# A change to a kernel

A Trainium2 kernel in raw Bass. Each change is traced through the code before it is run; then its result is given, and at the end why.

## The inputs

The reference program's inputs, by name, type and shape:

~~~text
L0_attn_x: float32 [2, 2048, 256]
L0_attn_Wq: float32 [2, 128, 256]
L0_attn_Wk: float32 [128, 256]
L0_attn_Wv: float32 [128, 256]
L0_attn_Wo: float32 [256, 256]
L0_ffn_Wg: float32 [256, 8]
L0_ffn_bg: float32 [8]
L0_ffn_Wt: float32 [256, 1]
L0_ffn_bt: float32 [1]
L0_ffn_W1: float32 [8, 256, 1024]
L0_ffn_b1: float32 [8, 1024]
L0_ffn_W2: float32 [8, 1024, 256]
L0_ffn_b2: float32 [8, 256]
L0_c: float32 [2, 256]
L0_wmod: float32 [256, 1536]
~~~

## The kernel

This version passes the check below. Parts that the changes do not touch are left out, as marked.

~~~python
from contextlib import ExitStack
import concourse.bass as bass
from concourse import mybir
F32 = mybir.dt.float32
F32R = mybir.dt.float32r
ALU = mybir.AluOpType
ACT = mybir.ActivationFunctionType
AX_X = mybir.AxisListType.X
P = 128
B, T, D = 2, 2048, 256
HS, NH = 128, 2
E, FF = 8, 1024
KD = D // P
NT = T // P
TILES = B * NT
FT = FF // P
UNIT = 4
UTOK = UNIT * P
UNITS = TILES // UNIT
QKV = (NH + 2) * HS
ROT = (NH + 1) * HS
SCALE = float(HS) ** -0.5
EPS = 1e-5
XS = 6
PT_SLOTS = 3
NG = E + 1
MAX_THRESHOLD = 0.125
GT = NT // 2
WO_STEPS = 7
G1_STEPS, G2_STEPS = 2, 12
PAIRS = 2
FS = FT // 2
GROUPS = B * E * PAIRS * FS
SLOTS = 4
RING = 5
SPLIT_STEPS = 12
def ok(t):
    return 0 <= t < NT
def groups_of(t):
    return (t + 2) // 2
def blocks_of(t, g):
    return range(2 * g, min(2 * g + 2, t + 1))
def chunks_of(t):
    return t // 4 + 1
def stages_by_kind():
    kinds = {k: [(k, t, 0) for t in range(NT)] for k in ("hT", "qkv", "rope", "rotT", "O", "Y", "gate")}
    kinds.update({k: [(k, s, 0) for s in range(-3, NT + 2)] for k in ("norm", "rstd", "xn")})
    kinds["wo"] = [("wo", 0, 0)]
    kinds.update({k: [(k, half, 0) for half in range(NT // GT)] for k in ("G1", "G2")})
    kinds["normT"] = [("normT", s, 0) for s in range(-2, NT + 3)]
    for k in ("S", "M", "E"):
        kinds[k] = [(k, t, 4 * h + c) for t in range(NT) for h in range(NH) for c in range(chunks_of(t))]
    kinds["N"] = [("N", t, h) for t in range(NT) for h in range(NH)]
    for k in ("T", "PV"):
        kinds[k] = [(k, t, g) for t in range(NT) for g in range(groups_of(t))]
    return kinds
STAGES = stages_by_kind()
AT = {stage: n + 1 for stages in STAGES.values() for n, stage in enumerate(stages)}
TOTAL = {kind: len(stages) for kind, stages in STAGES.items()}
def parts_of(stage):
# ... lines 61 to 63 left out
    if kind == "S":
        was = t if head else t - 1
        after = [("rotT", t, 0, "DVE")]
        if ok(was) and chunk < chunks_of(was):
            after.append(("E", was, (1 - head) * 4 + chunk, "ACT"))
        return [("PE", 1.25 * w + 53 * (chunk == chunks_of(t) - 1), after)]
# ... lines 70 to 122 left out
        before = [("hT", t + 1, 0, "POOL")]
# ... lines 124 to 127 left out
PATIENCE = {
# ... lines 129 to 135 left out
PASS_ON = 220
def order_stages(patience):
# ... lines 138 to 148 left out
    while heads:
        best = None
        for (engine, kind), i in heads.items():
            stage, length, after = queues[engine, kind][i]
            if engine == "PE" and kind in ("T", "normT"):
                bank = f"T{turn % 2}"
            elif engine == "PE" and kind in ("qkv", "Y", "rotT"):
                bank = "M"
            else:
                bank = None
            if bank and last_in[bank]:
                after = after + [(*last_in[bank], reader[last_in[bank][0]])]
            if kind == "T" and engine in ("PE", "ACT") and i >= PT_SLOTS:
                after = after + [(*STAGES["PV"][i - PT_SLOTS], "PE")]
            if any(x not in ends for x in after):
                continue
            start = max([free[engine]] + [ends[x] + (PASS_ON if x[3] != engine else 60) for x in after
                                          if not (engine == "PE" and kind == "T" and x[0] == "PV")])
            rank = (start + patience[engine].get(kind, 0), start)
            if best is None or rank < best[0]:
# ... lines 169 to 179 left out
ORDER, _ = order_stages(PATIENCE)
def turns(kinds, banks):
    bank, before, last = {}, {}, [None] * banks
    for n, stage in enumerate(stage for stage in ORDER["PE"] if stage[0] in kinds):
        bank[stage], before[stage] = n % banks, last[n % banks]
        last[n % banks] = stage
    return bank, before
T_BANK, T_BEFORE = turns(("T", "normT"), 2)
_, M_BEFORE = turns(("qkv", "Y", "rotT"), 1)
def adaln_block(nc, x, wqkvT, woT, wgt, bgt, w1, b1, w2, b2, c, wmod, cos, sin, ident, mask, out):
    xf = x.rearrange("b (t p) d -> p (b t) d", p=P)
    of = out.rearrange("b (t p) d -> p (b t) d", p=P)
    x1_dram = nc.dram_tensor("x1_scratch", [P, TILES, D], F32).ap()
    gT_dram = nc.dram_tensor("gates_scratch", [B, NT * E, P], F32).ap()
    outer = ExitStack()
    with outer:
        def sem(name):
            return outer.enter_context(nc.semaphore(name))
        def psum(name, shape):
            return outer.enter_context(nc.psum_tensor(name, shape, F32))
        def keep(name, shape, dt=F32):
            return outer.enter_context(nc.sbuf_tensor(name, shape, dt))
# ... lines 202 to 204 left out
        m_ps = psum("m_ps", [P, 512])
        h2f = keep("h2f", [P, B, PAIRS, KD, 2 * UTOK])
        w1_raw = keep("w1_raw", [P, 2, KD, 2 * P])
        w2_raw = keep("w2_raw", [P, 2, 2, D])
# ... lines 209 to 249 left out
        pe_prod, pe_down, pe_y = sem("pe_prod"), sem("pe_down"), sem("pe_y")
        act_p1, act_g, act_hi = sem("act_p1"), sem("act_g"), sem("act_hi")
        dve_u2, dve_u3, dve_c22 = sem("dve_u2"), sem("dve_u3"), sem("dve_c22")
        dve_c21, dve_c12, dve_lo = sem("dve_c21"), sem("dve_c12"), sem("dve_lo")
        dve_evict, pool_acc = sem("dve_evict"), sem("pool_acc")
        pe_turn, dve_turn, pool_out = sem("pe_turn"), sem("dve_turn"), sem("pool_out")
        pe_fin, dve_fin, pool_fin, dve_out = sem("pe_fin"), sem("dve_fin"), sem("pool_fin"), sem("dve_out")
        l_x1 = [sem(f"l_x1_{i}") for i in range(4)]
        s_out = [sem(f"s_out{i}") for i in range(4)]
        def load_weights(eng, q):
            e, f = q // FS % E, q % FS
            eng.dma_start(w1_raw[:, q % 2, :, :], w1[e].rearrange("(k p) n -> p k n", p=P)[
                :, :, f * 2 * P:(f + 1) * 2 * P]).then_inc(l_raw[q % 2], 16)
            eng.dma_start(w2_raw[:, q % 2, :, :], w2[e, f * 2 * P:(f + 1) * 2 * P, :].rearrange(
                "(i p) n -> p i n", p=P)).then_inc(l_raw[q % 2], 16)
        def split_weights(pool, q, hi, lo, both):
# ... lines 266 to 268 left out
            if q > 0:
                pool.wait_ge(pool_split, first)
            nc.gpsimd.tensor_tensor(w_sums[:, 0, :], a[:, 0, 1, :], a[:, 1, 1, :], ALU.add).then_inc(pool_split, 1)
            nc.gpsimd.tensor_tensor(w_sums[:, 2, :], a[:, 0, 0, :], a[:, 0, 1, :],
                                    ALU.subtract).then_inc(pool_split, 1)
            nc.gpsimd.tensor_copy(hi[:, 0, :], a[:, 0, 0, :]).then_inc(pool_split, 1)
            nc.gpsimd.tensor_copy(hi[:, 1:3, :], a[:, 1, :, :]).then_inc(pool_split, 1)
            pool.wait_ge(pool_split, first + 1)
            nc.gpsimd.tensor_tensor(w_sums[:, 1, :], w_sums[:, 0, :], a[:, 0, 0, :],
                                    ALU.subtract).then_inc(pool_split, 1)
            nc.gpsimd.tensor_copy(both[:, :, 0, :], w2_raw[:, q % 2, :, :]).then_inc(pool_split, 1)
            pool.wait_ge(pool_split, first + 5)
            nc.gpsimd.tensor_tensor(w_sums[:, 3, :], a[:, 1, 0, :], w_sums[:, 1, :],
                                    ALU.subtract).then_inc(pool_split, 1)
            nc.gpsimd.tensor_tensor(lo[:, 0, :], a[:, 0, 0, :], hi[:, 0, :].bitcast(F32),
                                    ALU.subtract).then_inc(pool_split, 1)
            nc.gpsimd.tensor_tensor(lo[:, 1:3, :], a[:, 1, :, :], hi[:, 1:3, :].bitcast(F32),
                                    ALU.subtract).then_inc(pool_split, 1)
            pool.wait_ge(pool_split, first + 7)
            nc.gpsimd.tensor_copy(hi[:, 3:7, :], w_sums[:]).then_inc(pool_split, 1)
            nc.gpsimd.tensor_tensor(both[:, :, 1, :], w2_raw[:, q % 2, :, :], both[:, :, 0, :].bitcast(F32),
                                    ALU.subtract).then_inc(pool_split, 1)
            pool.wait_ge(pool_split, first + 10)
            nc.gpsimd.tensor_tensor(lo[:, 3:7, :], w_sums[:], hi[:, 3:7, :].bitcast(F32),
                                    ALU.subtract).then_inc(pool_split, 1)
        def wait_alone(eng, *waits):
            waits = [(w, v if isinstance(v, int) else eng.to_reg(v)) for w, v in waits]
            eng.wait_ge(l_ident, 16)
            for w in waits:
                eng.wait_ge(*w)
        attention = ExitStack()
        with attention:
            def sb(name, shape, dt=F32):
                return attention.enter_context(nc.sbuf_tensor(name, shape, dt))
# ... lines 303 to 326 left out
            def h2_cols(b, t):
                return h2f[:, b, t // 8, :, t % 8 * P:(t % 8 + 1) * P]
# ... lines 329 to 338 left out
            def done(sem_, b, kind, t, g=0, times=1, minus=0):
                return (sem_, b * (TOTAL[kind] * times) + AT[kind, t, g] * times - minus)
            def batch_end(eng, b):
                wait_alone(eng, (act_hf, (b + 1) * TOTAL["normT"]),
                           (dve_G2, b * (NT // GT * G2_STEPS) + NT // GT * G2_STEPS),
                           (dve_x1, b * NT + NT))
            attention_block = ExitStack()
            block = attention_block.enter_context(nc.Block())
            def free_after(n):
                return max(t for t in range(NT) if t % XS == n % XS)
# ... lines 349 to 385 left out
            def x_loaded(b, t):
                per = len(range(t % XS, NT, XS))
                return s_x[t % XS], b * (per * 16) + (t // XS + 1) * 16
            @block.tensor
            def _(pe):
# ... lines 391 to 408 left out
                def m_bank_free(b, stage):
                    was = M_BEFORE[stage]
                    if was:
                        reader = {"qkv": act_V, "Y": dve_x1, "rotT": dve_rot}[was[0]]
                        pe.wait_ge(*done(reader, b, *was))
                def t_bank_free(b, stage):
                    was = T_BEFORE[stage]
                    if was:
                        pe.wait_ge(*done(dve_T if was[0] == "T" else act_hf, b, *was))
                for b in range(B):
                    for stage in ORDER["PE"]:
                        kind, t, g = stage
                        if kind == "S":
# ... lines 422 to 425 left out
                            was = t if h else t - 1
                            if ok(was) and chunk < chunks_of(was):
                                pe.wait_ge(*done(act_E, b, "E", was, (1 - h) * 4 + chunk))
                            w = min(512, (t + 1) * P - chunk * 512)
                            keys = slice(chunk * 512, chunk * 512 + w)
                            diag = chunk == chunks_of(t) - 1
                            q1, q2 = (q[:, t % 2, h * P:(h + 1) * P] for q in (q_hi, q_lo))
# ... lines 433 to 449 left out
                        elif kind == "PV":
# ... lines 451 to 460 left out
                            for j in blocks_of(t, g):
                                r = slice((j % 2) * NH * P, (j % 2 + 1) * NH * P)
                                nc.tensor.matmul(o, v_hi[:, j, :], pT_hi[:, slot, r], start=(j == 0), stop=False)
                                nc.tensor.matmul(o, v_hi[:, j, :], pT_lo[:, slot, r], start=False, stop=False)
# ... lines 465 to 602 left out
            def _(dve):
                made = [0]
                def step(ins):
                    made[0] += 1
                    ins.then_inc(s_pre_d, 1)
                    dve.wait_ge(s_pre_d, made[0])
# ... lines 609 to 626 left out
                for b in range(B):
                    nc.vector.tensor_copy(mod_b[:].unsqueeze(1), mod_cols[:, b:b + 1, :, :]).then_inc(s_batch, 1)
                    for kind, t, g in ORDER["DVE"]:
# ... lines 630 to 653 left out
                        elif kind == "gate":
# ... lines 655 to 657 left out
                            nc.vector.tensor_tensor(logits[:, t, :], o_ps[:, NH * P:NH * P + NG], bgt_sb[:],
                                                    ALU.add).then_inc(dve_logits, 1)
                        elif kind == "G1":
                            made = lambda n: dve.wait_ge(*done(dve_G1, b, "G1", t, 0, G1_STEPS, G1_STEPS - n))
                            tiles = slice(t * GT, (t + 1) * GT)
                            dve.wait_ge(*done(dve_logits, b, "gate", t * GT + GT - 1))
                            if t > 0:
# ... lines 665 to 669 left out
                        elif kind == "G2":
                            def step(ins, n):
                                ins.then_inc(dve_G2, 1)
                                dve.wait_ge(*done(dve_G2, b, "G2", t, 0, G2_STEPS, G2_STEPS - n))
# ... lines 674 to 684 left out
                            step(nc.vector.scalar_tensor_tensor(row_b[:], row_a[:], 0.0, row_a[:],
                                                                ALU.is_equal, ALU.add), 10)
                            step(nc.vector.reciprocal(thr_b[:], row_b[:]), 11)
                            nc.vector.tensor_tensor(gates[:, b * NT + t * GT:b * NT + (t + 1) * GT, :], weights[:],
                                                    wide(thr_b), ALU.mult).then_inc(dve_G2, 1)
                        elif kind == "rope":
# ... lines 691 to 698 left out
                            nc.vector.tensor_tensor(turned(rot, 1), turned(rot_c, 1), turned(rot_s, 0),
                                                    ALU.add).then_inc(dve_odd, 1)
                        elif kind == "rotT":
                            dve.wait_ge(*done(act_rot, b, "rotT", t, 0, 2))
# ... lines 703 to 707 left out
                        elif kind == "Y":
# ... lines 709 to 716 left out
                            nc.vector.scalar_tensor_tensor(y0_sb[:], m_ps[:, 0:D], rsums[:, 0:1], x_sb[:, t % XS, :],
                                                           ALU.mult, ALU.add).then_inc(dve_y0, 1)
                            dve.wait_ge(*done(dve_y0, b, "Y", t))
                            if t >= 2:
                                dve.wait_ge(*done(dve_xn, b, "xn", t))
                            dve.wait_ge(s_st[t % 2], b * (NT // 2 * 16) + t // 2 * 16 + 16)
                            nc.vector.scalar_tensor_tensor(x1_sb[:, t % 2, :], m_ps[:, D:2 * D], rsums[:, 1:2],
                                                           y0_sb[:], ALU.mult, ALU.add).then_inc(dve_x1, 1)
                        elif kind == "norm":
                            s = t
# ... lines 727 to 741 left out
                            def step(ins, n):
                                ins.then_inc(dve_wo, 1)
                                dve.wait_ge(*done(dve_wo, b, "wo", 0, 0, WO_STEPS, WO_STEPS - n))
# ... lines 745 to 768 left out
                    batch_end(dve, b)
            @block.gpsimd
            def _(pool):
                pool.wait_ge(l_wqkv, 16)
                nc.gpsimd.tensor_copy(wqkv_hi[:], wqkv_raw).then_inc(s_pre_p, 1)
                pool.wait_ge(s_pre_p, 1)
                nc.gpsimd.tensor_tensor(wqkv_lo[:], wqkv_raw, wqkv_hi[:].bitcast(F32),
                                        ALU.subtract).then_inc(s_pre_p, 1)
                pool.wait_ge(s_pre_p, 2)
                for b in range(B):
                    for kind, t, g in ORDER["POOL"]:
                        if kind == "hT":
                            pool.wait_ge(*done(act_hT, b, "hT", t))
                            nc.gpsimd.tensor_tensor(hT_lo[:], hf[:], hT_hi[:].bitcast(F32),
                                                    ALU.subtract).then_inc(pool_hT, 1)
                        elif kind == "qkv":
                            pool.wait_ge(*done(act_V, b, "qkv", t))
                            nc.gpsimd.tensor_tensor(v_lo[:, t, :], qkv[:, ROT:QKV], v_hi[:, t, :].bitcast(F32),
                                                    ALU.subtract).then_inc(pool_V, 1)
                        elif kind == "rope":
                            half = lambda a: a[:, 0:ROT].rearrange("p (n i) -> p n i", i=HS // 2)
                            if t == 0:
                                pool.wait_ge(l_cos, 16)
# ... lines 792 to 795 left out
                            for to, table, made in ((rot_c, cos_sb, pool_cos), (rot_s, sin_sb, pool_sin)):
                                nc.gpsimd.tensor_tensor(half(to), half(qkv),
                                                        table[:, t:t + 1, :].broadcast_to(
                                                            [P, 2 * (NH + 1), HS // 2]),
                                                        ALU.mult).then_inc(made, 1)
                        elif kind == "norm":
                            wait_alone(pool, done(dve_norm, b, "norm", t))
                            nc.gpsimd.tensor_scalar(var_eps[:], mv[:, :, 1], EPS, None, ALU.add).then_inc(pool_var, 1)
                        elif kind == "rstd":
                            made = lambda n: done(pool_ln, b, "rstd", t, 0, 4, 4 - n)
                            pool.wait_ge(*done(act_rstd, b, "norm", t))
                            nc.gpsimd.tensor_tensor(rs1[:], rs0[:], rs0[:], ALU.mult).then_inc(pool_ln, 1)
                            pool.wait_ge(*made(1))
                            nc.gpsimd.tensor_tensor(rs2[:], rs1[:], var_eps[:], ALU.mult).then_inc(pool_ln, 1)
                            wait_alone(pool, made(2))
                            nc.gpsimd.tensor_scalar(rs3[:], rs2[:], -0.5, 1.5, ALU.mult, ALU.add).then_inc(pool_ln, 1)
                            pool.wait_ge(*made(3))
                            if t > -3:
                                pool.wait_ge(*done(dve_xn, b, "xn", t - 1))
                            nc.gpsimd.tensor_tensor(rstd[:], rs0[:], rs3[:], ALU.mult).then_inc(pool_ln, 1)
                        if b == B - 1 and kind == "rstd" and t in (NT - 2, NT - 1):
                            q = t - (NT - 2)
                            split_weights(pool, q, w1_hi[q], w1_lo[q], w2_both[q])
# ... lines 819 to 821 left out
        with mixture:
            def mx(name, shape, dt=F32):
                return mixture.enter_context(nc.sbuf_tensor(name, shape, dt))
            t_hi = [mx(f"t_hi{i}", [P, 7, UTOK], F32R) for i in range(PAIRS)]
            t_lo = [mx(f"t_lo{i}", [P, 7, UTOK], F32R) for i in range(PAIRS)]
            for i in range(2, SLOTS):
                w1_hi.append(mx(f"w1_hi{i}", [P, 7, P], F32R))
                w1_lo.append(mx(f"w1_lo{i}", [P, 7, P], F32R))
                w2_both.append(mx(f"w2_both{i}", [P, 2, 2, D], F32R))
            h_hi, h_lo = mx("h_hi", [P, RING, UTOK], F32R), mx("h_lo", [P, RING, UTOK], F32R)
            g_sb = mx("g_sb", [P, 2, UTOK])
            p1_u3, u2 = mx("p1_u3", [P, UTOK]), mx("u2", [P, UTOK])
            c_sb = mx("c_sb", [P, 2, UTOK])
            b2_cols = mx("b2_cols", [P, E, KD])
            g_rows = mx("g_rows", [P, 2 * UTOK])
            y_sb = mx("y_sb", [P, 2, KD, UTOK])
            o_sb = mx("o_sb", [P, 2 * D])
            t_sums = mx("t_sums", [P, 4, UTOK])
            slabs = [t_sums[:, 2 * i:2 * i + 2, :].rearrange("p k n -> p (k n)").rearrange(
                "p (t d) -> p t d", d=D) for i in range(2)] + [
# ... lines 842 to 844 left out
            def acc_of(b, p, u):
                return h2f[:, b, p, :, u * UTOK:(u + 1) * UTOK]
            def parts(n):
                return n // (E * PAIRS * FS), n // (PAIRS * FS) % E, n // FS % PAIRS, n % FS
            def slice_of(n):
                return n // (PAIRS * FS) * FS + n % FS
            A11, A12, A22, S1, S2, S3, S4 = range(7)
            B11, B21, B22, T1, T2, T3, T4 = range(7)
            MADE = ("c11", "c22", "c21", "c12")
            USED = ("c11", "c21", "c22", "c12")
            WHERE = {"c11": (0, 0), "c12": (0, 1), "c21": (1, 0), "c22": (1, 1)}
            def made(n, block):
                return n * 4 + MADE.index(block)
            def used(n, block):
                return n * 4 + USED.index(block)
            def adds_before(r, u):
                return 2 * (r - PAIRS * (1 + r // (E * PAIRS))) + u
            LAST = B * E * PAIRS - 1
            TURNS = ([(0, p, i) for p in range(PAIRS) for i in range(FS)]
                     + [(1, p, i) for p in (1, 0) for i in range(FS)])
            PARTIAL_FROM = GROUPS - 7
            TURN_AT = {}
            for k in range(16):
                TURN_AT[PARTIAL_FROM + k - 8 if k >= 8 else (E + 1) * PAIRS * FS + k] = k
            def turn_source(k):
                b, p, i = TURNS[k]
                r = LAST - PAIRS if (b, p) == (1, 1) else (b * E + E - 1) * PAIRS + p
                return b, p, i // 2, i % 2, r
            def slab_of(k):
                b, p, i = TURNS[k]
                v = (b * PAIRS + p) * 2 + i // 2
                return v, slabs[v % 4].rearrange("p t d -> p (t d)")[:, i % 2 * 2 * D:(i % 2 + 1) * 2 * D]
            with nc.Block() as block:
                @block.sync
                def _(sp):
                    sp.dma_start(b2_cols[:], b2.rearrange("e (k p) -> p e k", p=P), allow_slow_non_contiguous=True).then_inc(l_b2, 16)
                    def load_gates(r):
                        b, e, p = parts(r * FS)[0:3]
                        if r > 0:
                            sp.wait_ge(dve_evict, r * 4)
                        sp.dma_start(g_rows[:].rearrange("p (t n) -> p t n", n=P),
                                     gT_dram[b].rearrange("(t e) n -> e t n", e=E)[
                                         e, p * 2 * UNIT:(p + 1) * 2 * UNIT, :].partition_broadcast(
                                             P)).then_inc(l_g, 16)
                    def load_x1(v):
                        sp.dma_start(slabs[v % 4], x1_dram[:, v * UNIT:(v + 1) * UNIT, :]).then_inc(l_x1[v % 4], 16)
                    def store(v):
                        sp.wait_ge(pool_out, 2 * v + 2 if v < 4 else 2 * v + 6)
                        sp.dma_start(of[:, v * UNIT:(v + 1) * UNIT, :], slabs[v % 4]).then_inc(s_out[v % 4], 16)
                    def store_then_load(v):
                        store(v)
                        sp.wait_ge(s_out[v % 4], 16)
                        load_x1(v + 4)
                    for q in range(2, B * E * FS):
                        if q == FS:
# ... lines 900 to 903 left out
                            load_gates(0)
                        if q >= 6 and q % FS == 2:
                            load_gates((q - 6) // FS * 2 + 1)
                        sp.wait_ge(pool_split, (q - 1) * SPLIT_STEPS)
                        load_weights(sp, q)
                        if q >= 9 and q % FS == 1:
                            load_gates((q - 9) // FS * 2 + 2)
                        if q == E * FS + 5:
# ... lines 912 to 920 left out
                        if q in (E * FS + 10, E * FS + 11):
                            store_then_load(q - E * FS - 8)
                    for r in (LAST - 1, LAST):
                        load_gates(r)
                    for v in (4, 5):
# ... lines 926 to 934 left out
                def _(pe):
                    def product(n, bank, a, b_, start, stop):
                        p, slot = parts(n)[2], slice_of(n) % SLOTS
                        hi, lo = w1_hi[slot][:, a, :], w1_lo[slot][:, a, :]
                        nc.tensor.matmul(bank, hi, t_hi[p][:, b_, :], start=start, stop=False, skip_group_check=True)
                        nc.tensor.matmul(bank, hi, t_lo[p][:, b_, :], start=False, stop=False, skip_group_check=True)
                        nc.tensor.matmul(bank, lo, t_hi[p][:, b_, :], start=False, stop=stop,
                                         skip_group_check=True).then_inc(pe_prod, 1)
                    def tokens_ready(n, b_):
                        b, e, p, f = parts(n)
                        if e > 0 or f > 0:
                            return
                        if b == 0 and p == 0:
                            if b_ in (B11, B21, B22):
                                pe.wait_ge(t_raw, (B11, B21, B22).index(b_) + 1)
                            else:
                                pe.wait_ge(t_low, (T2, T3, T1, T4).index(b_) + 1)
                        else:
                            pe.wait_ge(pool_tlo, (2 * b + p) * 3)
                            pe.wait_ge(dve_tlo, (2 * b + p) * 4)
                    def down(n, name):
                        b, e, p, fs = parts(n)
                        f, u = WHERE[name]
                        slot, ring = slice_of(n) % SLOTS, made(n, name) % RING
                        first = fs == 0 and name in ("c11", "c22")
                        last = fs == FS - 1 and name in ("c21", "c12")
                        before = n // FS - 1
                        pe.wait_ge(dve_lo, made(n, name) + 1)
                        for k in range(KD):
                            if first and before >= 0:
                                pe.wait_ge(dve_evict, before * 4 + u * 2 + k + 1)
                            elif first and u == 1:
                                pe.wait_ge(dve_gT, 1)
                            w_hi, w_lo = (w2_both[slot][:, f, i, k * P:(k + 1) * P] for i in range(2))
# ... lines 969 to 971 left out
                            done_ = nc.tensor.matmul(o, w_hi, h_lo[:, ring, :], start=False, stop=last,
                                                     skip_group_check=True)
                            if last and k == 0:
                                done_.then_inc(pe_y, 1)
                        done_.then_inc(pe_down, 1)
                    def turned(source, bank, tiles, made_by):
                        for i, t in enumerate(tiles):
                            for k in range(KD):
                                last = nc.tensor.transpose(bank[:, i * D + k * P:i * D + (k + 1) * P],
                                                           source[:, k, t * P:(t + 1) * P], ident_sb[:])
                        last.then_inc(made_by, 1)
                    def turn(n):
                        k = TURN_AT[n]
                        b, p, u, half, r = turn_source(k)
                        pe.wait_ge(dve_u2, min(n + 1, GROUPS))
                        pe.wait_ge(pool_acc, adds_before(r, u) + 1)
                        turned(acc_of(b, p, u), bank_b, (2 * half, 2 * half + 1), pe_turn)
                    for b in range(B):
                        last = nc.tensor.transpose(m_ps[:, b * P:(b + 1) * P],
# ... lines 991 to 993 left out
                    for n in range(GROUPS + 1):
# ... lines 995 to 1037 left out
                        else:
                            pe.wait_ge(dve_evict, LAST * 4 + 2)
                            for i, bank in enumerate((bank_a, bank_g)):
                                if i == 0:
                                    pe.wait_ge(act_hi, made(GROUPS - 1, "c11") + 1)
                                else:
                                    pe.wait_ge(dve_c21, GROUPS)
                                turned(y_sb[:, 0, :, :], bank, (2 * i, 2 * i + 1), pe_fin)
                        if n > 0:
                            down(n - 1, "c12")
                    pe.wait_ge(dve_evict, LAST * 4 + 4)
                    pe.wait_ge(dve_c12, GROUPS)
                    turned(y_sb[:, 1, :, :], bank_h, (0, 1), pe_fin)
                    pe.wait_ge(dve_turn, len(TURNS))
                    turned(y_sb[:, 1, :, :], bank_b, (2, 3), pe_fin)
                @block.scalar
                def _(act):
                    h = h2f[:, 0, 0, :, :]
                    nc.scalar.activation(t_hi[0][:, B11, :], h[:, 0, 0:UTOK], ACT.Copy).then_inc(t_cast, 1)
                    nc.scalar.activation(t_hi[0][:, B21:B22 + 1, :], h[:, 1, :].rearrange("p (u n) -> p u n", u=2),
                                         ACT.Copy).then_inc(t_cast, 1)
# ... lines 1059 to 1062 left out
                    def hidden(n, name, source):
                        e, f = parts(n)[1], 2 * parts(n)[3] + WHERE[name][0]
                        m = made(n, name)
                        bias = b1_cols[:, e * FT + f:e * FT + f + 1]
                        if m >= 2:
                            act.wait_ge(dve_lo, m - 1)
                        nc.scalar.activation(g_sb[:, m % 2, :], source, ACT.Gelu_apprx_tanh, bias=bias).then_inc(act_g, 1)
                        if m >= RING:
                            before = m - RING
                            act.wait_ge(pe_down, used(before // 4, MADE[before % 4]) + 1)
                        nc.scalar.activation(h_hi[:, m % RING, :], source, ACT.Gelu_apprx_tanh, bias=bias).then_inc(act_hi, 1)
                    def cast_tokens(n):
                        b, e, p, f = parts(n + FS)
                        if n + FS >= GROUPS or e > 0 or f == FS - 1:
                            return
                        k = 2 * b + p - 1
                        x = h2f[:, b, p, :, :]
                        if f == 0:
                            if b > 0:
                                act.wait_ge(pe_prod, 7 * (n + FS - E * PAIRS * FS + (E - 1) * PAIRS * FS + FS))
                            nc.scalar.activation(t_hi[p][:, B11, :], x[:, 0, 0:UTOK], ACT.Copy).then_inc(act_traw, 1)
                            nc.scalar.activation(t_hi[p][:, B21:B22 + 1, :], x[:, 1, :].rearrange(
                                "p (u n) -> p u n", u=2), ACT.Copy).then_inc(act_traw, 1)
                        else:
                            for i, part in enumerate((T1, T3) if f == 1 else (T2, T4)):
                                act.wait_ge(dve_tsum, k * 4 + 2 * f + i - 1)
                                nc.scalar.activation(t_hi[p][:, part, :], t_sums[:, part - T1, :],
                                                     ACT.Copy).then_inc(act_tsum, 1)
                    for n in range(GROUPS):
                        b, e, p, f = parts(n)
                        act.wait_ge(pe_prod, 7 * n + 1)
                        if n > 0:
                            act.wait_ge(dve_c22, n)
                        nc.scalar.activation(p1_u3[:], bank_a, ACT.Copy).then_inc(act_p1, 1)
                        cast_tokens(n)
                        act.wait_ge(pe_prod, 7 * n + 3)
                        hidden(n, "c11", bank_a)
                        act.wait_ge(dve_c22, n + 1)
                        hidden(n, "c22", c_sb[:, 0, :])
                        act.wait_ge(dve_c21, n + 1)
                        hidden(n, "c21", c_sb[:, 1, :])
                        act.wait_ge(dve_c12, n + 1)
                        hidden(n, "c12", c_sb[:, 0, :])
                @block.vector
                def _(dve):
                    h = h2f[:, 0, 0, :, :]
                    t_f32 = lambda part: t_sums[:, part - T1, :]
                    nc.vector.tensor_tensor(t_f32(T1), h[:, 0, UTOK:2 * UTOK], h[:, 0, 0:UTOK],
                                            ALU.subtract).then_inc(t_sum, 1)
                    dve.wait_ge(t_sum, 1)
                    nc.vector.tensor_tensor(t_f32(T2), h[:, 1, UTOK:2 * UTOK], t_f32(T1),
                                            ALU.subtract).then_inc(t_sum, 1)
                    nc.vector.tensor_tensor(t_f32(T3), h[:, 1, UTOK:2 * UTOK], h[:, 0, UTOK:2 * UTOK],
                                            ALU.subtract).then_inc(t_sum, 1)
                    dve.wait_ge(t_sum, 2)
                    nc.vector.tensor_tensor(t_f32(T4), h[:, 1, 0:UTOK], t_f32(T2),
                                            ALU.subtract).then_inc(t_sum, 1)
                    dve.wait_ge(t_sum, 4)
                    for i, part in enumerate((T2, T3, T1, T4)):
                        dve.wait_ge(t_cast, 3 + i)
                        nc.vector.tensor_tensor(t_lo[0][:, part, :], t_f32(part), t_hi[0][:, part, :].bitcast(F32),
                                                ALU.subtract).then_inc(t_low, 1)
                    dve.wait_ge(pe_gT, 1)
                    nc.vector.tensor_copy(o_sb[:, 0:B * P], m_ps[:, 0:B * P]).then_inc(dve_gT, 1)
                    def low(n, name):
                        m = made(n, name)
                        dve.wait_ge(act_g, m + 1)
                        dve.wait_ge(act_hi, m + 1)
                        nc.vector.tensor_tensor(h_lo[:, m % RING, :], g_sb[:, m % 2, :], h_hi[:, m % RING, :].bitcast(F32),
                                                ALU.subtract).then_inc(dve_lo, 1)
                    def evict(n, u):
                        b, e, p, f = parts(n)
                        r = n // FS
                        dve.wait_ge(l_g, (r + 1) * 16)
                        if e > 0:
                            if e > 1:
                                dve.wait_ge(pool_acc, adds_before(r - 1, u) + 1)
                        elif b + p == 0:
                            dve.wait_ge(t_cast, 2)
                            dve.wait_ge(t_raw, 3)
                        else:
                            dve.wait_ge(pool_tlo, (2 * b + p) * 3)
                            dve.wait_ge(act_traw, (2 * b + p) * 2)
                        to = acc_of(b, p, u) if e == 0 else y_sb[:, u, :, :]
                        for k in range(KD):
                            if k == 0:
                                dve.wait_ge(pe_y, r * 2 + u + 1)
                            else:
                                dve.wait_ge(pe_down, used(n, "c21" if u == 0 else "c12") + 1)
                            nc.vector.scalar_tensor_tensor(to[:, k, :], y_banks[u][k], b2_cols[:, e, k:k + 1],
                                                           g_rows[:, u * UTOK:(u + 1) * UTOK], ALU.add,
                                                           ALU.mult).then_inc(dve_evict, 1)
                    def scaled(to, bank, b, done_):
                        nc.vector.tensor_tensor(to.rearrange("p (t d) -> p t d", d=D),
                                                bank.rearrange("p (t d) -> p t d", d=D),
                                                out_gates[:, b:b + 1, D:2 * D].broadcast_to([P, 2, D]),
                                                ALU.mult).then_inc(done_, 1)
                    def turn(n):
                        k = TURN_AT[n]
                        dve.wait_ge(pe_turn, k + 1)
                        if k == 0:
                            dve.wait_ge(s_gT, 16)
                        else:
                            dve.wait_ge(pool_out, k)
                        scaled(o_sb[:], bank_b, TURNS[k][0], dve_turn)
                    def sum_tokens(n):
                        b, e, p, f = parts(n + FS)
                        if n + FS >= GROUPS or e > 0:
                            return
                        k = 2 * b + p - 1
                        x = h2f[:, b, p, :, :]
                        part_of = lambda part: t_sums[:, part - T1, :]
                        if f > 1:
                            for i, part in enumerate((T1, T3) if f == 2 else (T2, T4)):
                                dve.wait_ge(act_tsum, 4 * k + 2 * (f - 2) + i + 1)
                                nc.vector.tensor_tensor(t_lo[p][:, part, :], part_of(part),
                                                        t_hi[p][:, part, :].bitcast(F32),
                                                        ALU.subtract).then_inc(dve_tlo, 1)
                            return
                        if f == 0:
                            if k == 0:
                                dve.wait_ge(t_low, 4)
                            else:
                                dve.wait_ge(dve_tlo, 4 * k)
                            nc.vector.tensor_tensor(part_of(T1), x[:, 0, UTOK:2 * UTOK], x[:, 0, 0:UTOK],
                                                    ALU.subtract).then_inc(dve_tsum, 1)
                            nc.vector.tensor_tensor(part_of(T3), x[:, 1, UTOK:2 * UTOK], x[:, 0, UTOK:2 * UTOK],
                                                    ALU.subtract).then_inc(dve_tsum, 1)
                        else:
                            dve.wait_ge(dve_tsum, k * 4 + 1)
                            nc.vector.tensor_tensor(part_of(T2), x[:, 1, UTOK:2 * UTOK], part_of(T1),
                                                    ALU.subtract).then_inc(dve_tsum, 1)
                            dve.wait_ge(dve_tsum, k * 4 + 3)
                            nc.vector.tensor_tensor(part_of(T4), x[:, 1, 0:UTOK], part_of(T2),
                                                    ALU.subtract).then_inc(dve_tsum, 1)
                    dve.wait_ge(l_b2, 16)
                    for n in range(GROUPS + 1):
                        ups = n < GROUPS
                        ends = n % FS == 0 and n > 0
                        if 0 < n <= GROUPS:
                            low(n - 1, "c12")
                        if ups:
                            dve.wait_ge(act_p1, n + 1)
                            dve.wait_ge(pe_prod, 7 * n + 2)
                            if n > 0:
                                dve.wait_ge(dve_c12, n)
                            nc.vector.tensor_tensor(u2[:], bank_b, p1_u3[:], ALU.add).then_inc(dve_u2, 1)
                        if n > 1 and n % FS == 1:
                            evict(n - 2, 1)
                        if n % FS != 1:
                            sum_tokens(n)
                        if ups:
                            dve.wait_ge(dve_u2, n + 1)
                            dve.wait_ge(pe_prod, 7 * n + 4)
                            nc.vector.tensor_tensor(p1_u3[:], bank_g, u2[:], ALU.add).then_inc(dve_u3, 1)
                            low(n, "c11")
                            dve.wait_ge(dve_u3, n + 1)
                            dve.wait_ge(pe_prod, 7 * n + 5)
                            if n > 0:
                                dve.wait_ge(act_hi, made(n - 1, "c12") + 1)
                            nc.vector.tensor_tensor(c_sb[:, 0, :], bank_h, p1_u3[:], ALU.add).then_inc(dve_c22, 1)
                            dve.wait_ge(pe_prod, 7 * n + 6)
                            if n > 0:
                                dve.wait_ge(act_hi, made(n - 1, "c21") + 1)
                            nc.vector.tensor_tensor(c_sb[:, 1, :], bank_g, u2[:], ALU.add).then_inc(dve_c21, 1)
                        if ends:
                            evict(n - 1, 0)
                        if ups and n in TURN_AT:
                            turn(n)
                        if n % FS == 1:
                            sum_tokens(n)
                        if ups:
                            dve.wait_ge(pe_prod, 7 * n + 7)
                            dve.wait_ge(act_hi, made(n, "c22") + 1)
                            nc.vector.tensor_tensor(c_sb[:, 0, :], bank_h, u2[:], ALU.add).then_inc(dve_c12, 1)
                        if ups:
                            low(n, "c22")
                            low(n, "c21")
                    turn(GROUPS)
                    dve.wait_ge(dve_c22, GROUPS)
                    dve.wait_ge(dve_c12, GROUPS)
                    for i, (to, bank) in enumerate(((p1_u3[:], bank_a), (u2[:], bank_g))):
                        dve.wait_ge(pe_fin, i + 1)
                        scaled(to, bank, B - 1, dve_fin)
                    evict(GROUPS - 1, 1)
                    dve.wait_ge(dve_lo, 4 * GROUPS)
                    for i, (to, bank) in enumerate(((g_sb[:, 0, :], bank_h), (g_sb[:, 1, :], bank_b))):
                        dve.wait_ge(pe_fin, i + 3)
                        scaled(to, bank, B - 1, dve_fin)
                    dve.wait_ge(dve_fin, 4)
                    dve.wait_ge(pool_out, len(TURNS))
                    tile = slabs[3].rearrange("p t d -> p (t d)")[:, 2 * D:4 * D]
                    nc.vector.tensor_tensor(tile, tile, g_sb[:, 1, :], ALU.add).then_inc(dve_out, 1)
                @block.gpsimd
                def _(pool):
                    h = h2f[:, 0, 0, :, :]
                    for i, (part, k, u) in enumerate(((B11, 0, 0), (B21, 1, 0), (B22, 1, 1))):
                        pool.wait_ge(t_cast, 1 if part == B11 else 2)
                        nc.gpsimd.tensor_tensor(t_lo[0][:, part, :], h[:, k, u * UTOK:(u + 1) * UTOK],
                                                t_hi[0][:, part, :].bitcast(F32), ALU.subtract).then_inc(t_raw, 1)
                    def tokens(b, p):
                        x = h2f[:, b, p, :, :]
                        k = 2 * b + p - 1
                        hi, lo = t_hi[p], t_lo[p]
                        for i, (part, source) in enumerate(((B11, x[:, 0:1, 0:UTOK]), (B21, x[:, 1:2, 0:UTOK]),
                                                            (B22, x[:, 1:2, UTOK:2 * UTOK]))):
                            pool.wait_ge(act_traw, 2 * k + min(i, 1) + 1)
                            nc.gpsimd.tensor_tensor(lo[:, part:part + 1, :], source,
                                                    hi[:, part:part + 1, :].bitcast(F32),
                                                    ALU.subtract).then_inc(pool_tlo, 1)
                    def split(q):
                        if q >= SLOTS:
                            before = q - SLOTS
                            n = before // FS * (PAIRS * FS) + FS + before % FS
                            pool.wait_ge(pe_down, 4 * (n + 1))
                        split_weights(pool, q, w1_hi[q % SLOTS], w1_lo[q % SLOTS], w2_both[q % SLOTS])
                    def add(r):
                        b, e, p = parts(r * FS)[0:3]
                        if e == 0 or r == LAST:
                            return
                        for u in range(2):
                            acc = acc_of(b, p, u)
                            pool.wait_ge(dve_evict, r * 4 + u * 2 + 2)
                            if e > 1:
                                pool.wait_ge(pool_acc, adds_before(r - PAIRS, u) + 1)
                            for k in range(KD):
                                for half in (slice(0, UTOK // 2), slice(UTOK // 2, UTOK)):
                                    last = nc.gpsimd.tensor_tensor(acc[:, k, half], acc[:, k, half],
                                                                   y_sb[:, u, k, half], ALU.add)
                            last.then_inc(pool_acc, 1)
                    def turn(k):
                        v, tile = slab_of(k)
                        pool.wait_ge(dve_turn, k + 1)
                        pool.wait_ge(l_x1[v % 4], (v // 4 + 1) * 16)
                        nc.gpsimd.tensor_tensor(tile, tile, o_sb[:], ALU.add).then_inc(pool_out, 1)
                    split(2)
                    split(3)
                    for n in range(GROUPS + 1):
                        if n == PARTIAL_FROM:
                            add((n - 2) // FS)
                        j, i = divmod(n - 6, PAIRS * FS)
                        if n >= 6 and i < FS and j * FS + FS + i < B * E * FS:
                            split(j * FS + FS + i)
                        for b, p in ((0, 1), (1, 0), (1, 1)):
                            if n == (b * E * PAIRS + p - 1) * FS:
                                tokens(b, p)
                        if n > 1 and n % FS == 1 and n != PARTIAL_FROM:
                            add((n - 2) // FS)
                        if n in TURN_AT:
                            turn(TURN_AT[n])
                    for i, source in enumerate((p1_u3[:], u2[:], g_sb[:, 0, :])):
                        tile = slabs[2 + i // 2].rearrange("p t d -> p (t d)")[:, i % 2 * 2 * D:(i % 2 + 1) * 2 * D]
                        pool.wait_ge(dve_fin, i + 1)
                        pool.wait_ge(pool_out, len(TURNS))
                        nc.gpsimd.tensor_tensor(tile, tile, source, ALU.add).then_inc(pool_fin, 1)
def kernel(L0_attn_x, L0_attn_Wq, L0_attn_Wk, L0_attn_Wv, L0_attn_Wo, L0_ffn_Wg, L0_ffn_bg, L0_ffn_Wt, L0_ffn_bt,
           L0_ffn_W1, L0_ffn_b1, L0_ffn_W2, L0_ffn_b2, L0_c, L0_wmod):
    import numpy as np
    import concourse.bacc as bacc
    from concourse.bass_utils import run_bass_kernel_spmd
    A = np.asarray
    order = np.r_[0:HS:2, 1:HS:2]
    heads = [A(L0_attn_Wq)[0][order], A(L0_attn_Wq)[1][order], A(L0_attn_Wk)[order], A(L0_attn_Wv)]
    theta = np.float32(10000.0) ** (np.float32(-2.0) * np.arange(0, HS, 2, dtype=np.float32) / np.float32(HS))
    angles = np.arange(T, dtype=np.float32)[:, None] * theta.astype(np.float32)[None, :]
    rows = np.arange(P)
    mask = np.where(rows[None, :] > rows[:, None], np.float32(-2.0 ** 127), np.float32(0))
    arrays = {
        "x": A(L0_attn_x),
        "wqkvT": np.concatenate(heads, axis=0).T,
        "woT": A(L0_attn_Wo).T,
        "wgt": np.concatenate([A(L0_ffn_Wg), A(L0_ffn_Wt)], axis=1),
        "bgt": np.concatenate([A(L0_ffn_bg), A(L0_ffn_bt)]),
        "w1": A(L0_ffn_W1),
        "b1": A(L0_ffn_b1).reshape(E * FT, P).T,
        "w2": A(L0_ffn_W2),
        "b2": A(L0_ffn_b2),
        "c": A(L0_c).reshape(B, KD, P).transpose(2, 1, 0),
        "wmod": A(L0_wmod),
        "cos": np.cos(angles.astype(np.float64)).astype(np.float32),
        "sin": np.sin(angles.astype(np.float64)).astype(np.float32),
        "ident": np.eye(P, dtype=np.float32),
        "mask": mask.astype(np.float32),
    }
    arrays = {f"{n}_dram": np.ascontiguousarray(a) for n, a in arrays.items()}
    nc = bacc.Bacc("TRN2", target_bir_lowering=False, num_devices=1)
    args = [nc.dram_tensor(n, a.shape, mybir.dt.from_np(a.dtype), kind="ExternalInput").ap()
            for n, a in arrays.items()]
    args.append(nc.dram_tensor("out_dram", (B, T, D), F32, kind="ExternalOutput").ap())
    adaln_block(nc, *args)
    r = run_bass_kernel_spmd(nc, [arrays], core_ids=[0])
    return r.results[0]["out_dram"]
~~~

## The check

Each version is built for the chip and then run in the instruction-level simulator with its race detector on. The run must end, and the outputs must be finite and agree with the reference within bounds. A version can fail by a data race, a semaphore race, a deadlock, NaN or inf, wrong values, a read of memory that it has not written, or a refusal by the build. The simulator fills memory that was never written with NaN and refuses most reads of bytes that still belong to an earlier tile.

## Change 1, to the kernel above

~~~diff
--- before.py
+++ after.py
@@ -1285,11 +1285,7 @@
                             pool.wait_ge(dve_evict, r * 4 + u * 2 + 2)
                             if e > 1:
                                 pool.wait_ge(pool_acc, adds_before(r - PAIRS, u) + 1)
-                            for k in range(KD):
-                                for half in (slice(0, UTOK // 2), slice(UTOK // 2, UTOK)):
-                                    last = nc.gpsimd.tensor_tensor(acc[:, k, half], acc[:, k, half],
-                                                                   y_sb[:, u, k, half], ALU.add)
-                            last.then_inc(pool_acc, 1)
+                            nc.gpsimd.tensor_tensor(acc, acc, y_sb[:, u, :, :], ALU.add).then_inc(pool_acc, 1)
                     def turn(k):
                         v, tile = slab_of(k)
                         pool.wait_ge(dve_turn, k + 1)
@@ -1306,8 +1302,10 @@
                         for b, p in ((0, 1), (1, 0), (1, 1)):
                             if n == (b * E * PAIRS + p - 1) * FS:
                                 tokens(b, p)
-                        if n > 1 and n % FS == 1 and n != PARTIAL_FROM:
-                            add((n - 2) // FS)
+                        if n > 2 and n % FS == 2 and n < PARTIAL_FROM:
+                            add((n - 3) // FS)
+                        if n == PARTIAL_FROM + FS:
+                            add(LAST - 1)
                         if n in TURN_AT:
                             turn(TURN_AT[n])
                     for i, source in enumerate((p1_u3[:], u2[:], g_sb[:, 0, :])):
~~~

### Trace

1. The diff, in order.
- Hunk 1, `add`: four quarter adds per u become one `tensor_tensor(acc, acc, y_sb[:, u, :, :])`, with `pool_acc` +1 per u as before.
- Hunk 2, Pool's main loop: `add` leaves `n % FS == 1` with `(n - 2) // FS` for `n % FS == 2`, `n < PARTIAL_FROM`, with `(n - 3) // FS`. `add(LAST - 1)` gets its own line at `n == PARTIAL_FROM + FS`. It touches `y_sb`, `h2f`, `pool_acc`, `dve_evict` and the order against `split` and `turn`.

2. Constants: FS = 4, PAIRS*FS = 8, GROUPS = 128, PARTIAL_FROM = 121, LAST = 31.
Old calls: n=5 gives r=0, n=9 gives r=1, n=117 gives r=28, n=121 gives r=29 and n=125 gives r=30.
New calls: n=6 gives 0, n=10 gives 1, n=118 gives 115//4 = 28, the untouched line at 121 gives 119//4 = 29, and 125 gives 30. Every r appears once, ascending, so the `adds_before` values keep their meaning.

3. Shapes of the merged add: `acc_of` is `h2f[:, b, p, :, u*512:(u+1)*512]`, [128, 2, 512]; `y_sb[:, u, :, :]` is [128, 2, 512]. All are fp32 in SBUF, legal for GpSimd, with partitions on dim 0. Input and output of `acc` coincide element for element. The one increment now covers all the data. Nothing fails here.

4. Can the later add deadlock? Pool at n=30 runs `split(16)` before `add(6)`. Here before=12, so its wait is for group 28: `pe_down` 116. Group 28 opens r=7 and needs r=6 evicted; those evictions wait for `add(5)`, which Pool runs at n=26. No cycle.
At n=14, `split(8)` has before=4 and waits for group 12, `pe_down` 52. That needs evictions of r=2 (e=1), which wait for no add. No cycle.
The late turns at 125 to 128 need `add(30)`, still ahead of `turn` at n=125. The early turns at 72 to 79 need r=14 and 15, added at n=62 and 66. Closed.

5. Who protects `y_sb` from being overwritten while an add reads it? In `evict`: `if e > 1: dve.wait_ge(pool_acc, adds_before(r - 1, u) + 1)`. For e=1 there is no `pool_acc` wait. r=2 (b=0, e=1, p=0) is the first writer of `y_sb`. r=3 (e=1, p=1) writes the same `y_sb[:, u]` that `add(2)` reads, also with no such wait, so another chain must order the pair.

6. The old chain for u=0: `evict(15, 0)` runs in DVE's iteration n=16, after `pe_prod` 7*16+6. Group 16 uses slice_of(16) = 8, whose weights come from `split(8)`. Pool ran `add(2)` at n=13 and `split(8)` at n=14 (divmod(8, 8) = (1, 0)), so weights of slice 8 implied that the add was past.

7. The new order: Pool at n=14 meets the split branch first, then `add((14 - 3) // 4)` = `add(2)`. The products of group 16 now need only `split(8)`, which precedes the add, and the chain is gone.

8. Does another edge replace it?
- `l_g` 64: `load_gates(3)` is issued at q=10, before that trip's split wait; the previous one, at q=9, is `pool_split` 96, splits 0 to 7. No.
- `pe_y` for r=3 comes from group 15, slice 7, split at Pool n=9. No.
- `dve_evict` is DVE's own semaphore, and the `act_hi` and `dve_lo` values concern groups up to 16. No.
- The printed PE `pool_acc` wait is in `turn`, first used at n=72.
- u=1: `evict(15, 1)` comes at DVE n=17 after `pe_prod` 7*17+2, which needs slice 9 and `split(9)` at Pool n=15, after `add(2)`. That half stays covered.
PE lines 995 to 1037 and the front of `split_weights` are left out. The need for slice 8 is all the printed lines imply for group 16.

9. Batch 1 repeats it: `add(18)` follows `split(40)` at n=78, while `evict(79, 0)` for r=19 (e=1) runs at DVE n=80 on slice 40 without a `pool_acc` wait. For e > 1 the explicit wait closes the pair.

10. Weighing: coverage of r, shapes and progress hold. `add(2)` reading `y_sb[:, 0]` on Pool and `evict(15, 0)` writing it on DVE have no ordering in the printed lines. The Trainium skill's architecture overview says engines are independent and synchronize only through semaphores. In time the add probably finishes long before the write, so the values would likely survive, but a race detector should report the unordered pair. The forecast is a data race on `y_sb[:, 0]`, first at r=3.

Verdict before the run: it fails with a data race (chance of passing: 10 in 100).

### Result

The version failed with a data race.

~~~text
RaceCondition: Single-core race (core 0)
WRITE(y_sb) without proper synchronization with prior op READ(y_sb) which is Pool instruction #460, but this WRITE is only synchronized with Pool instructions through #459.
Prior Instruction I-24180 :  PL TensorTensor wait:S[dve_evict]>=10 out=[dt.float32@h2f_set:[[8192, 128], [1024, 2], [1, 512]]] in=[dt.float32@h2f_set:[[8192, 128], [1024, 2], [1, 512]], dt.float32@y_sb_set:[[2048, 128], [1, 1024]]] op=AluOpType.add  update:S[pool_acc]++1
Current Instruction I-20367 : DVE TensorScalarPtr wait:S[pe_y]>=7 out=[dt.float32@y_sb_set:[[2048, 128], [1, 512]]] in=[dt.float32@tr_ps_set:[[1024, 128], [1, 512]], dt.float32@b2_cols_set+2:[[16, 128], [1, 1]], dt.float32@g_rows_set:[[1024, 128], [1, 512]]] op0=AluOpType.add reverse0=False op1=AluOpType.mult reverse1=False apply_transpose=False is_tensor_scalar_addr=False is_scalar_tensor_tensor=True is_tensor_tensor_scan=False negate_second_output=False  update:S[dve_evict]++1
~~~

## Trying a fix

Step 7 found this fault. The Pool read with `dve_evict` >= 10 is `add(2)`, u=0; the DVE write with `pe_y` >= 7 is `evict(15, 0)`, r=3. The missing wait goes in `evict`; `r > PAIRS` also mends step 9's r=19 and makes r=18 explicit.

~~~diff
--- before.py
+++ after.py
@@ -1136,5 +1136,5 @@
                         dve.wait_ge(l_g, (r + 1) * 16)
                         if e > 0:
-                            if e > 1:
+                            if r > PAIRS:
                                 dve.wait_ge(pool_acc, adds_before(r - 1, u) + 1)
                         elif b + p == 0:
~~~

For r=3 the waits become `pool_acc` 1 and 2, which `add(2)` supplies; r=19 gets 29 and 30 from `add(18)`; r=18 gets 27 and 28 from `add(15)`. Only r=2 skips the wait, as nothing has read `y_sb`. Deadlock is the new risk, but `add(2)` needs only evictions at DVE n=12 and 13, and `split(8)` needs group 12, all before n=16. Left-out lines could still hide a second ordering lost with the move. Chance of passing: 90 in 100.

The patched version passed the check.

The run confirms that the new wait orders `evict(15, 0)` behind `add(2)`; the patched version was not run on a chip. The patch cures the fault and keeps both hunks. "also mends step 9's r=19" is false: `pool_out` already ordered that pair, so nothing there needed mending. The r=18 wait is likewise spare, and the printed lines show no further place.

## Why change 1 failed

The deciding rule is in the code and the message: a write on one engine must be synchronized with the prior read of the same bytes on another engine, directly or through a chain. Before the change no direct wait protected this half of `y_sb` at r=3. Its order came from Pool's program, where the add stood ahead of the split whose weights DVE's later wait on the products implied. The Trainium skill's architecture overview calls unsynchronized access to the same memory a real hazard, so a chip could read overwritten partial outputs; not run.

The trace in hindsight. The forecast of a data race was right. Steps 6 and 7 decided it. Step 9, that batch 1 repeats the fault, is false. DVE's `turn` at n=79 (k=7) waits for `pool_out` 7, the increment of Pool's `turn(6)` at n=78, which stands after `add(18)` in that trip, so `add(18)` is ordered before `evict(79, 0)` at DVE n=80. The result settles step 8's doubt over PE lines 995 to 1037 and the front of `split_weights`: no left-out edge orders the pair at r=3. The message does not name step 9's pair; the patched version's wait for 29 adds a direct edge to a pair that was already ordered. Step 10's view that the values would likely survive is not run.

To carry over. When a consumer is moved later in one engine's program, recheck each buffer whose reuse was ordered only through a neighbouring instruction's semaphore, especially where the explicit wait is conditional, as with `if e > 1` here.
